# A change to a kernel

A Trainium2 kernel in raw Bass. Each change is traced through the code before it is run; then its result is given, and at the end why.

## The inputs

The reference program's inputs, by name, type and shape:

~~~text
L0_attn_x: float32 [16, 512, 256]
L0_attn_wq: float32 [256, 256]
L0_attn_bq: float32 [256]
L0_attn_wk: float32 [256, 256]
L0_attn_bk: float32 [256]
L0_attn_wv: float32 [256, 256]
L0_attn_bv: float32 [256]
L0_attn_wbeta: float32 [256, 16]
L0_attn_bbeta: float32 [16]
L0_attn_wo: float32 [256, 256]
L0_attn_bo: float32 [256]
L0_attn_w1: float32 [256, 1024]
L0_attn_b1: float32 [1024]
L0_attn_w2: float32 [1024, 256]
L0_attn_b2: float32 [256]
L0_attn_ln1_scale: float32 [256]
L0_attn_ln2_scale: float32 [256]
L0_ffn_weight: float32 [256, 256]
L0_ffn_disha: float32 [64, 256]
~~~

## The kernel

This version passes the check below. Parts that the changes do not touch are left out, as marked.

~~~python
from contextlib import ExitStack
import concourse.bass as bass
from concourse import mybir
F32 = mybir.dt.float32
F16 = mybir.dt.float16
ALU = mybir.AluOpType
ACT = mybir.ActivationFunctionType
P = 128
B, S, D, H, FF = 16, 512, 256, 16, 1024
E = D // H
C = 32
CHUNKS = S // C
G4 = 4
# ... lines 14 to 22 left out
RH = G4 // 2
# ... lines 24 to 27 left out
class Rota:
    def __init__(self, banks, filled, act_read, dve_read, phases, done):
# ... lines 30 to 33 left out
        for ph, fills in phases.items():
            counts = [[0, 0, 0] for _ in banks]
            for i, (name, kind) in enumerate(fills):
# ... lines 37 to 39 left out
                counts[b][1] += "A" in kind
# ... lines 41 to 43 left out
    def bank(self, name):
        return self.banks[self.at[name][1]]
    def count(self, name, which, p):
        ph, b, before, _, _ = self.at[name]
# ... lines 48 to 51 left out
    def on_free(self, name, p):
        _, b, _, last, _ = self.at[name]
        which = 1 if last[-1] == "A" else 2
# ... lines 55 to 67 left out
class Steps:
    def __init__(self):
        self.n = 0
    def one(self):
        self.n += 1
        return 1
def gated_delta_block(nc, A):
    x, out = A["L0_attn_x"], A["out"]
    ctx = ExitStack()
    with ctx:
        def sb(name, shape, dt=F32):
            return ctx.enter_context(nc.sbuf_tensor(name, shape, dt))
# ... lines 80 to 93 left out
        bias_in = sb("bias_in", [1, 2, D])
        bias_rows = sb("bias_rows", [1, 2, 2, D], F16)
        ones_row = sb("ones_row", [1, P], F16)
        wqkv = sb("wqkv", [P, 2, 3, KT, D], F16)
        wbeta = sb("wbeta", [P, 2, KT, P], F16)
        wo = sb("wo", [P, 2, KT, D], F16)
        w1 = sb("w1", [P, 2, KT, FF], F16)
        w2 = sb("w2", [P, 2, MT, D], F16)
        wffn = sb("wffn", [P, 2, KT, D], F16)
        xa = sb("xa", [P, G4, D])
# ... lines 104 to 138 left out
            blocks = flat[:, 0:HH * bw].rearrange("p (h z u n) -> p h z u n", h=HH, z=2, n=P)
            diag = flat[:, :].rearrange("p (h w) -> p h w", h=HH)[:, :, 0:bw].rearrange("p h (v n) -> p h v n", n=P)
            return flat, blocks, diag
# ... lines 142 to 148 stand in the diff
        hd = sb("hd", [P, 2, KT, B * C], F16)
        ge = sb("ge", [P, 2, 2, HN])
        gg = sb("gg", [P, 2, MT, HN], F16)
        mv2, sdy, rdy = sb("mv2", [P, G4, 2]), sb("sdy", [P, G4]), sb("rdy", [P, G4])
        bn6d = sb("bn6d", [P, G4, 6])
# ... lines 154 to 168 left out
        xd_loaded, lnx_ready, ssq_ready = sem("xd_loaded"), sem("lnx_ready"), sem("ssq_ready")
        sdr_ready, hs1_ready = sem("sdr_ready"), sem("hs1_ready")
        gl_ready, y_stats, sdy_ready = sem("gl_ready"), sem("y_stats"), sem("sdy_ready")
        hs2_ready, out_stored, xd_free = sem("hs2_ready"), sem("out_stored"), sem("xd_free")
        dve_step, pool_step = sem("dve_step"), sem("pool_step")
# ... lines 174 to 180 stand in the diff
        t_fills = [(f"TF{i}", "AV") for i in range(4)]
        d2_fills = [("w20", "V")] + [(f"w11{m}", "A") for m in range(4)] + [("w21", "V"), ("h20", "AV"), ("h21", "AV"),
                                                           ("ff0", "V"), ("ff1", "V")]
# ... lines 184 to 188 left out
        def before_cd(ph, c):
# ... lines 190 to 192 left out
            return [("D1", c + (ph == "D2")), ("T", min(t, CHUNKS) if type(t) is int else t), ("D2", c)]
        ra = rota("a", [ps[4], ps[5]], {"A": a_fills}, lambda ph, c: [("A", c)])
        rd = rota("d", [ps[6], ps[7]], {"D1": d1_fills, "T": t_fills, "D2": d2_fills}, before_cd)
        def tokens(ap, c, b):
            return ap.rearrange("(r b) t d -> b t r d", b=BG)[b, bass.ds(c * C, C), :, :]
        def mm3(out_, lh, rh, first, last=True, skip=False):
            passes = ((0, 0), (0, 1), (1, 0))
            for n, (a, b) in enumerate(passes):
                ins = nc.tensor.matmul(out_, lh(a), rh(b), start=first and n == 0,
                                       stop=last and n == 2, skip_group_check=skip)
# ... lines 203 to 206 left out
            return nc.tensor.matmul(out_[hp], in_, ident[hp, hp], start=True, stop=True)
        def sp_load_a(sp, c, first=False):
            if not first:
# ... lines 210 to 223 stand in the diff
            for h in range(2):
                n = f"hT{h}"
                pe.wait_ge(hs_ready, a * G4 + (h + 1) * RH)
                pe.wait_ge(*ra.on_free(n, a))
                for r in range(RH):
                    for t in range(KT):
                        s = (r * KT + t) * P
                        ins = nc.tensor.transpose(ra.bank(n)[:, s:s + P],
                                                  xa[:, h * RH + r, t * P:(t + 1) * P], ident[:, :])
# ... lines 233 to 245 left out
        def pe_beta(pe, a):
            pe.wait_ge(*ra.on_free("beta", a))
            for t in range(KT):
                ins = mm3(ra.bank("beta")[:, :], lambda z: wbeta[:, z, t, :], lambda z: hf[:, z, t, :],
                          t == 0, t == KT - 1)
            ins.then_inc(ra.filled("beta"), 1)
# ... lines 252 to 260 left out
        def pe_norms_back(pe, a):
            for g in range(KT):
                n = f"kr{g}"
                pe.wait_ge(rn_ready, a * KT + g + 1)
                pe.wait_ge(*ra.on_free(n, a))
                for r in range(G4):
                    ins = nc.tensor.transpose(ra.bank(n)[:, r * P:(r + 1) * P], ksq[:, g, r * P:(r + 1) * P],
                                              ident[:, :])
                ins.then_inc(ra.filled(n), 1)
        def pe_gram(pe, a, r):
            pe.wait_ge(kblk_ready, a * G4 + r + 1)
            for g in range(KT):
                n = f"G{r}{g}"
                pe.wait_ge(*ra.on_free(n, a))
                for b in range(BG):
                    u = g * BG + b
                    ins = mm3(ra.bank(n)[:, b * P:(b + 1) * P],
                              lambda z: kblk[:, z, u, :, :].rearrange("p q t -> p (q t)"),
                              lambda z: kqm[:, z, u, :, :, :].rearrange("p h a t -> p (h a t)"), True)
                ins.then_inc(ra.filled(n), 1)
# ... lines 281 to 321 left out
        def pe_u(pe, c, r):
# ... lines 323 to 334 left out
        def pe_s_and_o(pe, c, k, r):
# ... lines 336 to 355 left out
        def pe_out_proj(pe, d):
            for h in range(2):
                n = f"x1{h}"
                pe.wait_ge(o_ready, d * G4 + (h + 1) * RH)
                pe.wait_ge(*rd.on_free(n, d))
                for r in range(RH):
                    add_row(rd.bank(n)[:, r * D:(r + 1) * D], 0)
                    for t in range(KT):
                        ins = mm3(rd.bank(n)[:, r * D:(r + 1) * D], lambda z: of[:, z, h * RH + r, t, :],
                                  lambda z: wo[:, z, t, :], False, t == KT - 1)
                ins.then_inc(rd.filled(n), 1)
        def pe_turn_d(pe, d, tag, ready):
            for h in range(2):
                n = f"{tag}{h}"
                pe.wait_ge(ready, d * G4 + (h + 1) * RH)
                pe.wait_ge(*rd.on_free(n, d))
                for r in range(RH):
                    for t in range(KT):
                        s = (r * KT + t) * P
                        ins = nc.tensor.transpose(rd.bank(n)[:, s:s + P], x1[:, h * RH + r, t * P:(t + 1) * P],
                                                  ident[:, :])
                ins.then_inc(rd.filled(n), 1)
        def pe_w1(pe, d, h, fills):
            pe.wait_ge(*rd.on_dve(f"h1{h}", d))
# ... lines 380 to 388 left out
        def pe_w2(pe, d, h, r):
# ... lines 390 to 393 left out
            add_row(rd.bank(n)[:, r * D:(r + 1) * D], 1)
            for m in range(MT):
                ins = mm3(rd.bank(n)[:, r * D:(r + 1) * D], lambda z: gg[:, z, m, r * P:(r + 1) * P],
                          lambda z: w2[:, z, m, :], False, m == MT - 1)
            if r == RH - 1:
                ins.then_inc(rd.filled(n), 1)
        def pe_ffn(pe, d):
            for h in range(2):
                n = f"ff{h}"
                pe.wait_ge(*rd.on_dve(f"h2{h}", d))
                pe.wait_ge(*rd.on_free(n, d))
                for r in range(RH):
                    s = (h * RH + r) * P
                    for t in range(KT):
                        ins = mm3(rd.bank(n)[:, r * D:(r + 1) * D], lambda z: hd[:, z, t, s:s + P],
                                  lambda z: wffn[:, z, t, :], t == 0, t == KT - 1)
                ins.then_inc(rd.filled(n), 1)
        def pe_chunk(pe, c, k, t=True, a=True, d=True):
# ... lines 412 to 432 stand in the diff
            pe_ksqs(pe, c, k, 0)
            if d:
                pe_w2(pe, c - 1, 0, 0)
            pe_u(pe, c, 0)
            if d:
                pe_w2(pe, c - 1, 0, 1)
            pe_s_and_o(pe, c, k, 0)
            pe_ksqs(pe, c, k, 1)
            if d:
                pe_w1(pe, c - 1, 1, [0, 1])
            pe_u(pe, c, 1)
            if d:
                pe_w1(pe, c - 1, 1, [2, 3])
            pe_s_and_o(pe, c, k, 1)
# ... lines 447 to 449 left out
            pe_u(pe, c, 2)
            if d:
# ... lines 452 to 465 stand in the diff
            return tile[:, z, :, h * HN:(h + 1) * HN].rearrange("p t (r n) -> p t r n", r=RH)
        def act_norm1(act, a):
            act.wait_ge(stats_ready, a + 1)
            nc.scalar.activation(sd1[:, :], mv[:, :, 1], ACT.Sqrt, bias=eps_ln[:, 0:1]).then_inc(sd1_ready, 1)
# ... lines 470 to 478 left out
        def act_keys(act, a):
            act.wait_ge(kn_split, a)
            for g in range(KT):
                n = f"k{g}"
                bias = qkv_bias[:, 0, g:g + 1]
                act.wait_ge(*ra.on_filled(n, a))
                nc.scalar.activation(kraw[:, g, :], ra.bank(n)[:, :], ACT.Identity, bias=bias)
                nc.scalar.activation(ksq[:, g, :], ra.bank(n)[:, :], ACT.Square,
                                     bias=bias).then_inc(ra.act_read(n), 1)
        def act_queries(act, a, k):
            for g in range(KT):
                n = f"q{g}"
                act.wait_ge(*ra.on_filled(n, a))
                nc.scalar.activation(kq[:, 0, k, 1, g, :], ra.bank(n)[:, :], ACT.Identity,
                                     bias=qkv_bias[:, 1, g:g + 1]).then_inc(ra.act_read(n), 1)
# ... lines 494 to 498 left out
        def act_values(act, a, k):
            for g in range(KT):
                n = f"v{g}"
                act.wait_ge(*ra.on_filled(n, a))
                nc.scalar.activation(vf[:, k, g, :], ra.bank(n)[:, :], ACT.Identity,
                                     bias=qkv_bias[:, 2, g:g + 1]).then_inc(ra.act_read(n), 1)
        def act_beta(act, a):
            act.wait_ge(*ra.on_filled("beta", a))
            act.wait_ge(beta_ready, a)
            nc.scalar.activation(beta_f[:, :], ra.bank("beta")[:, :], ACT.Tanh, bias=beta_bias[:, 0:1],
                                 scale=0.5).then_inc(ra.act_read("beta"), 1)
        def act_keys_high(act, a, k):
            for g in range(KT):
                act.wait_ge(*ra.on_dve(f"kr{g}", a))
                nc.scalar.activation(kq[:, 0, k, 0, g, :], kraw[:, g, :], ACT.Copy).then_inc(knhi_ready, 1)
        def act_gram(act, a, r):
            for g in range(KT):
                n = f"G{r}{g}"
                act.wait_ge(*ra.on_filled(n, a))
                src = ra.bank(n)[:, :].rearrange("p (b h s) -> p b h s", b=BG, h=HH)[:, :, :, 0:C]
                dst = gram.rearrange("p (b g h) i -> p b g h i", b=B, g=KT)
                nc.scalar.activation(dst[:, r * BG:(r + 1) * BG, g, :, :], src,
                                     ACT.Copy).then_inc(ra.act_read(n), 1)
        def act_p_high(act, a, k, r):
            act.wait_ge(*ra.on_dve(f"G{r}0", a))
            act.wait_ge(*ra.on_dve(f"G{r}1", a))
            nc.scalar.activation(p_part(0, k, r), ptmp[:, :, :, :], ACT.Copy).then_inc(phi_ready, 1)
# ... lines 526 to 537 left out
        def act_state(act, c):
            act.wait_ge(ds_done, c * G4)
            nc.scalar.activation(st[:, 0, :], state[:, :], ACT.Copy).then_inc(sh_ready, 1)
# ... lines 541 to 547 left out
        def act_t_blocks(act, c, r):
            act.wait_ge(u_filled, c * G4 + r)
            if r == 0:
                act.wait_ge(*rd.on_act("TF3", c))
            for q in range(Q4):
                ins = nc.scalar.activation(tblk[:, 0, :, q, :], tt[:, 0, r * UN:(r + 1) * UN, :], ACT.Copy,
                                           scale=quad_col[:, q:q + 1])
            ins.then_inc(thi_ready, 1)
# ... lines 556 to 558 left out
        def act_u(act, c, r):
            act.wait_ge(u_filled, c * G4 + r + 1)
            nc.scalar.activation(uc[:, r % 2, 0, :], ubank[:, 0:UN * E], ACT.Copy).then_inc(uh_ready, 1)
        def act_o(act, c, r, d):
            act.wait_ge(o_filled, c * G4 + r + 1)
            if d:
                act.wait_ge(*rd.on_filled(f"x1{r // RH}", c - 1))
            src = xbank[r % 2][:, :].rearrange("p (b g s) -> p g b s", b=BG, g=KT)[:, :, :, C:2 * C]
            dst = of[:, 0, r, :, :].rearrange("p g (b t) -> p g b t", b=BG)
            nc.scalar.activation(dst, src, ACT.Copy).then_inc(oh_ready, 1)
# ... lines 569 to 575 stand in the diff
            for r in range(G4):
                act.wait_ge(*rd.on_dve(f"x1{r // RH}", d))
                nc.scalar.activation(ge[:, r // 2, r % 2, :], x1[:, r, :], ACT.Square,
                                     accum_out=ssq[:, r:r + 1]).then_inc(ssq_ready, 1)
            act.wait_ge(ssq_ready, (d + 1) * G4)
            nc.scalar.activation(sdr[:, :], ssq[:, :], ACT.Sqrt, bias=eps_rms[:, 0:1],
                                 scale=1.0 / D).then_inc(sdr_ready, 1)
        def act_turned_d(act, d, tag):
            for h in range(2):
                n = f"{tag}{h}"
                act.wait_ge(*rd.on_filled(n, d))
                nc.scalar.activation(col_halves(hd, 0, h), row_halves(rd.bank(n)),
                                     ACT.Copy).then_inc(rd.act_read(n), 1)
        def act_gelu(act, d, h, fills):
            for m2 in fills:
# ... lines 591 to 594 left out
                for j in range(2):
                    m = m2 * 2 + j
                    nc.scalar.activation(ge[:, m2 % 2, j, :], rd.bank(n)[:, j * HN:(j + 1) * HN],
                                         ACT.Gelu_apprx_tanh, bias=b1_cols[:, m:m + 1])
                    ins = nc.scalar.activation(gg[:, 0, m, :], rd.bank(n)[:, j * HN:(j + 1) * HN],
                                               ACT.Gelu_apprx_tanh, bias=b1_cols[:, m:m + 1])
                ins.then_inc(rd.act_read(n), 1)
        def act_norm_y(act, d):
# ... lines 603 to 630 stand in the diff
            act_t_blocks(act, c, 0)
            act_r(act, c, 0)
            act_u(act, c, 0)
            act_t_blocks(act, c, 1)
            act_o(act, c, 0, d)
            act_r(act, c, 1)
            if d:
                act_gelu(act, c - 1, 1, [0, 1])
            act_u(act, c, 1)
            act_t_blocks(act, c, 2)
            if d:
# ... lines 642 to 662 stand in the diff
            V.tensor_copy(rsd[:, k, :], rstd[:, :])
            V.scalar_tensor_tensor(out=nmr[:, k, :], in0=mv[:, :, 0], scalar=-1.0, in1=rstd[:, :],
                                   op0=ALU.mult, op1=ALU.mult).then_inc(dve_step, own.one())
            dve.wait_ge(dve_step, own.n)
        def dve_norm1(dve, a):
            dve.wait_ge(x_loaded, a * (16 * BG) + 16 * BG)
            for r in range(G4):
                V.bn_stats(bn6[:, r, :], xa[:, r, :]).then_inc(dve_step, own.one())
# ... lines 671 to 674 left out
        def dve_norm2(dve, a):
            dve.wait_ge(sd1_ready, a + 1)
            V.reciprocal(rstd[:, :], sd1[:, :]).then_inc(dve_step, own.one())
            dve.wait_ge(dve_step, own.n)
            V.tensor_tensor(ms[:, :], mv[:, :, 1], rstd[:, :], ALU.mult).then_inc(dve_step, own.one())
            dve.wait_ge(dve_step, own.n)
            V.tensor_tensor(ms[:, :], ms[:, :], rstd[:, :], ALU.mult).then_inc(dve_step, own.one())
            dve.wait_ge(dve_step, own.n)
            V.tensor_scalar(ms[:, :], ms[:, :], EPS_RMS, None, ALU.add).then_inc(ms_ready, 1)
        def dve_norm3(dve, a):
            dve.wait_ge(sd2_ready, a + 1)
            V.reciprocal(rr[:, :], sd2[:, :]).then_inc(dve_step, own.one())
            dve.wait_ge(dve_step, own.n)
            V.tensor_tensor(rr[:, :], rr[:, :], rstd[:, :], ALU.mult).then_inc(dve_step, own.one())
            dve.wait_ge(dve_step, own.n)
            for r in range(G4):
                V.tensor_scalar(xa[:, r, :], xa[:, r, :], mv[:, r, 0:1], rr[:, r:r + 1],
                                ALU.subtract, ALU.mult).then_inc(hs_ready, 1)
# ... lines 693 to 698 left out
        def dve_queries(dve, a, k):
            for g in range(KT):
                n = f"q{g}"
                dve.wait_ge(*ra.on_act(n, a))
                V.scalar_tensor_tensor(out=kq[:, 1, k, 1, g, :], in0=ra.bank(n)[:, :],
                                       scalar=qkv_bias[:, 1, g:g + 1], in1=kq[:, 0, k, 1, g, :],
                                       op0=ALU.add, op1=ALU.subtract).then_inc(ra.dve_read(n), 1)
        def dve_norms(dve, a):
            for g in range(KT):
                dve.wait_ge(*ra.on_act(f"ks{g}", a))
            V.tensor_scalar(sdk[:, :, :], sdk[:, :, :], EPS_K, None, ALU.add).then_inc(dve_step, own.one())
            dve.wait_ge(dve_step, own.n)
            V.reciprocal(rnk[:, :, :], sdk[:, :, :]).then_inc(dve_step, own.one())
            dve.wait_ge(dve_step, own.n)
            for g in range(KT):
                dst = ksq[:, g, :].rearrange("p (h e) -> p h e", e=E)
                V.tensor_copy(dst, rnk[:, g, :].unsqueeze(2).to_broadcast([P, G4 * 8, E])).then_inc(rn_ready, 1)
        def dve_beta(dve, a):
            dve.wait_ge(*ra.on_act("beta", a))
            V.tensor_scalar(beta_f[:, :], beta_f[:, :], 0.5, 0.5, ALU.mult, ALU.add).then_inc(dve_step, own.one())
            dve.wait_ge(dve_step, own.n)
            V.transpose(beta_t[:, :, :].rearrange("p b t -> p (b t)"), beta_f[:, :]).then_inc(dve_step, own.one())
            dve.wait_ge(dve_step, own.n)
            V.tensor_copy(beta_j[:, :].rearrange("p (b g) -> p b g", g=KT * HH),
                          beta_t[:, :, 0:KT * HH]).then_inc(beta_ready, 1)
        def dve_keys(dve, a):
            for g in range(KT):
                n = f"kr{g}"
                dve.wait_ge(*ra.on_filled(n, a))
                V.tensor_tensor(kraw[:, g, :], kraw[:, g, :], ra.bank(n)[:, :], ALU.mult).then_inc(ra.dve_read(n), 1)
        def dve_keys_low(dve, a, k):
            dve.wait_ge(knhi_ready, a * KT + KT)
            V.tensor_tensor(kq[:, 1, k, 0, :, :], kraw[:, :, :], kq[:, 0, k, 0, :, :],
                            ALU.subtract).then_inc(kn_split, 1)
            dve.wait_ge(kn_split, a + 1)
        def dve_key_blocks(dve, a, k, r, first=False):
# ... lines 735 to 746 left out
        def dve_p_mask(dve, a, r):
            dve.wait_ge(p_ready, a * G4 + r)
            for g in range(KT):
                n = f"G{r}{g}"
                dve.wait_ge(*ra.on_act(n, a))
                src = ra.bank(n)[:, :].rearrange("p (u s) -> p u s", s=2 * C)[:, :, C:2 * C]
                V.tensor_tensor(ptmp[:, g, :, :], src, causal[:, :].unsqueeze(1).to_broadcast([P, BG * HH, C]),
                                ALU.mult).then_inc(ra.dve_read(n), 1)
        def dve_p_low(dve, a, k, r):
            dve.wait_ge(phi_ready, a * G4 + r + 1)
            V.tensor_tensor(p_part(1, k, r), ptmp[:, :, :, :], p_part(0, k, r), ALU.subtract).then_inc(p_ready, 1)
        def dve_state(dve, c):
            dve.wait_ge(sh_ready, c + 1)
            V.tensor_tensor(st[:, 1, :], state[:, :], st[:, 0, :], ALU.subtract).then_inc(dve_step, own.one())
# ... lines 761 to 786 left out
        def dve_r(dve, c, k, r):
# ... lines 788 to 790 left out
            V.tensor_tensor(rf[:, :, :].rearrange("p (b g) t -> p b g t", b=BG), val, src,
                            ALU.subtract).then_inc(dve_step, own.one())
# ... lines 793 to 799 left out
        def dve_kj(dve, c, k, r):
            dve.wait_ge(ds_done, c * G4 + r)
            for z in range(2):
                V.transpose(kj[:, z, :, :].rearrange("p (g b) t -> p g (b t)", g=KT),
                            kq[:, z, k, 0, :, r * P:(r + 1) * P]).then_inc(dve_step, own.one())
# ... lines 805 to 809 left out
        def dve_u(dve, c, r):
            dve.wait_ge(uh_ready, c * G4 + r + 1)
            V.tensor_tensor(uc[:, r % 2, 1, :], ubank[:, 0:UN * E], uc[:, r % 2, 0, :],
                            ALU.subtract).then_inc(dve_step, own.one())
            dve.wait_ge(o_filled, c * G4 + r)
            dve.wait_ge(dve_step, own.n)
            src = uc[:, r % 2, :, :].rearrange("p z (u h d) -> p h (z u) d", h=HH, d=E)
            for q in range(Q4):
                ins = V.tensor_scalar(ub_diag[:, :, :, q * C:q * C + E], src, quad_col[:, q:q + 1], None, ALU.mult)
            ins.then_inc(ublk_ready, 1)
# ... lines 820 to 824 left out
        def dve_x1(dve, d):
            dve.wait_ge(lnx_ready, d + 1)
            for h in range(2):
                n = f"x1{h}"
                dve.wait_ge(*rd.on_filled(n, d))
# ... lines 830 to 839 stand in the diff
        def dve_turned_d(dve, d, tag):
            for h in range(2):
                n = f"{tag}{h}"
                dve.wait_ge(*rd.on_act(n, d))
                V.tensor_tensor(col_halves(hd, 1, h), row_halves(rd.bank(n)), col_halves(hd, 0, h),
                                ALU.subtract).then_inc(rd.dve_read(n), 1)
        def dve_gelu(dve, d, h, fills):
            for m2 in fills:
                dve.wait_ge(*rd.on_act(f"w1{h}{m2}", d))
# ... lines 849 to 881 stand in the diff
            dve_norm2(dve, a)
            dve_norm3(dve, a)
            dve_keep_norm(dve, k)
# ... lines 885 to 892 stand in the diff
                dve_p_mask(dve, a, r)
# ... lines 894 to 930 stand in the diff
            dve_r_low(dve, c, 0)
            dve_s_blocks(dve, c, 1)
# ... lines 933 to 939 stand in the diff
            dve_r_low(dve, c, 1)
            dve_s_blocks(dve, c, 2)
            if d:
                dve_gelu(dve, l, 1, [0, 1])
            dve_u(dve, c, 1)
            dve_t_blocks(dve, c, 2)
            if d:
                dve_gelu(dve, l, 1, [2, 3])
# ... lines 948 to 950 left out
            dve_r_low(dve, c, 2)
            dve_s_blocks(dve, c, 3)
# ... lines 953 to 980 stand in the diff
                pool.wait_ge(*rd.on_filled("TF2", a - 1))
                pool.wait_ge(*rd.on_filled("TF3", a - 1))
# ... lines 983 to 986 left out
            g.tensor_tensor(al[:, :, :, :], al[:, :, :, :], beta_i.unsqueeze(3).to_broadcast([P, C, Q2, C]),
                            ALU.mult).then_inc(pool_step, pown.one())
            g.memset(tl[:, :, :, :].rearrange("p i q m -> p (i q m)"), 0.0).then_inc(pool_step, pown.one())
# ... lines 990 to 994 left out
            ins.then_inc(pool_step, pown.one())
            pool.wait_ge(pool_step, pown.n)
            for j in range(C - 1):
# ... lines 998 to 1000 left out
                g.tensor_tensor(tmp, al[:, j + 1:C, :, j:j + 1].to_broadcast(shape),
                                tl[:, j:j + 1, :, 0:cols].to_broadcast(shape), ALU.mult).then_inc(pool_step, pown.one())
                pool.wait_ge(pool_step, pown.n)
                dst = tl[:, j + 1:C, :, 0:cols]
                last = g.tensor_tensor(dst, dst, tmp, ALU.subtract)
                if j == C - 2:
                    last.then_inc(inv_ready, 1)
                else:
                    last.then_inc(pool_step, pown.one())
# ... lines 1010 to 1012 left out
        w2_in = stage_a[:, KT * FF:KT * FF + MT * D].rearrange("p (t n) -> p t n", t=MT)
        sq_in = stage_t[:, 0:6 * KT * D].rearrange("p (w t n) -> p w t n", w=6, t=KT)
        dish = stage_t[:, 3072:3072 + D]
# ... lines 1016 to 1019 left out
        loads = [(w1_in, rows(A["L0_attn_w1"])), (w2_in, rows(A["L0_attn_w2"])),
                 (sq_in[:, 0], rows(A["L0_attn_wk"])), (sq_in[:, 1], rows(A["L0_attn_wq"])),
                 (sq_in[:, 2], rows(A["L0_attn_wv"])), (sq_in[:, 3], rows(A["L0_attn_wo"])),
                 (sq_in[:, 4], rows(A["L0_ffn_weight"])), (wb_in, rows(A["L0_attn_wbeta"])),
                 (dish[0:R64, :], A["L0_ffn_disha"]), (dish[R64:P, :], A["L0_ffn_disha"]),
                 (ln_cols[:, 0, :], A["L0_attn_ln1_scale"].rearrange("(t p) -> p t", p=P)),
                 (ln_cols[:, 1, :], A["L0_attn_ln2_scale"].rearrange("(t p) -> p t", p=P)),
                 (b1_cols[:, :], A["L0_attn_b1"].rearrange("(t p) -> p t", p=P)),
                 (bias_in[:, 0, :], A["L0_attn_bo"].rearrange("(a n) -> a n", a=1)),
                 (bias_in[:, 1, :], A["L0_attn_b2"].rearrange("(a n) -> a n", a=1))]
        for i, w in enumerate(("bk", "bq", "bv")):
            loads.append((qkv_bias[:, i, :], A[f"L0_attn_{w}"].rearrange("(t p) -> p t", p=P)))
        bb = A["L0_attn_bbeta"].rearrange("(g q h a) -> g q h a", g=KT, q=Q4, a=1)
# ... lines 1033 to 1035 left out
        def _(sp):
            for dst, src in loads:
                sp.dma_start(dst, src, allow_slow_non_contiguous=True).then_inc(w_loaded, 16)
            sp.wait_ge(setup_pool, 1)
            for dst, src in late:
# ... lines 1041 to 1057 stand in the diff
            g.memset(beta_bias[:, :], 0.0).then_inc(setup_pool, 1)
            for t in (ident, quad_col, head_col, causal):
                t2 = t[:, :] if len(t.shape) == 2 else t[:, :, :]
# ... lines 1061 to 1065 left out
            ins.then_inc(pool_step, pown.one())
            pool.wait_ge(pool_step, pown.n)
            g.affine_select(out=ident[:, :], in_=ident[:, :], compare_op=ALU.not_equal, fill=1.0, base=0,
                                 pattern=[[-1, P]], channel_multiplier=1).then_inc(pool_step, pown.one())
            pool.wait_ge(pool_step, pown.n)
            hc = head_col[:, :, :].rearrange("p q h -> p (q h)")
            g.affine_select(out=hc, in_=hc, compare_op=ALU.is_ge, fill=0.0, base=0,
                                 pattern=[[-E, 8]], channel_multiplier=1).then_inc(pool_step, pown.one())
            pool.wait_ge(pool_step, pown.n)
            g.affine_select(out=hc, in_=hc, compare_op=ALU.is_ge, fill=0.0, base=E - 1,
                                 pattern=[[E, 8]], channel_multiplier=-1).then_inc(pool_step, pown.one())
            pool.wait_ge(pool_step, pown.n)
            g.affine_select(out=quad_col[:, :], in_=quad_col[:, :], compare_op=ALU.is_ge, fill=0.0, base=0,
                                 pattern=[[-C, Q4]], channel_multiplier=1).then_inc(pool_step, pown.one())
            pool.wait_ge(pool_step, pown.n)
            g.affine_select(out=quad_col[:, :], in_=quad_col[:, :], compare_op=ALU.is_ge, fill=0.0,
                                 base=C - 1, pattern=[[C, Q4]], channel_multiplier=-1).then_inc(pool_step, pown.one())
            pool.wait_ge(pool_step, pown.n)
            for q in range(Q4):
                c = causal[q * C:(q + 1) * C, :]
                g.affine_select(out=c, in_=c, compare_op=ALU.is_ge, fill=0.0, base=0,
                                     pattern=[[1, C]], channel_multiplier=-1).then_inc(pool_step, pown.one())
                pool.wait_ge(pool_step, pown.n)
            g.tensor_tensor(par_col[:, :], head_col[:, 0, :], head_col[:, 1, :], ALU.add).then_inc(pool_step, pown.one())
            for q in range(2, Q4):
                pool.wait_ge(pool_step, pown.n)
                g.tensor_tensor(par_col[:, :], par_col[:, :], head_col[:, q, :],
                                ALU.add).then_inc(pool_step, pown.one())
# ... lines 1094 to 1107 left out
            with pool.Fori(1, CHUNKS // 2) as p:
# ... lines 1109 to 1114 left out
        def _(act):
# ... lines 1116 to 1130 left out
            act_values(act, 0, 0)
            act_beta(act, 0)
            act_keys_high(act, 0, 0)
            for r in range(G4):
                act_gram(act, 0, r)
                act_p_high(act, 0, 0, r)
# ... lines 1137 to 1141 left out
            with act.Fori(1, CHUNKS // 2 - 1) as p:
                act_chunk(act, p * 2 - 1, 1)
                act_chunk(act, p * 2, 0)
            act_chunk(act, CHUNKS - 3, 1)
            act_chunk(act, CHUNKS - 2, 0, t=False)
            act_chunk(act, CHUNKS - 1, 1, t=False, a=False)
            last = CHUNKS - 1
            act_layer_norm(act, last, 1)
            act_squares(act, last)
            act_turned_d(act, last, "h1")
            act_gelu(act, last, 0, range(4))
            act_gelu(act, last, 1, range(4))
            act_norm_y(act, last)
            act_turned_d(act, last, "h2")
        @block.tensor
        def _(pe):
# ... lines 1158 to 1166 left out
            pe.wait_ge(setup_dve, 3)
            pe_turn(pe, 0)
            pe_project(pe, 0, "k")
# ... lines 1170 to 1177 stand in the diff
            pe_turn(pe, 1)
            pe_chunk(pe, 0, 0, d=False)
            with pe.Fori(1, CHUNKS // 2 - 1) as p:
                pe_chunk(pe, p * 2 - 1, 1)
                pe_chunk(pe, p * 2, 0)
            pe_chunk(pe, CHUNKS - 3, 1)
            pe_chunk(pe, CHUNKS - 2, 0, t=False)
            pe_chunk(pe, CHUNKS - 1, 1, t=False, a=False)
            last = CHUNKS - 1
            pe_out_proj(pe, last)
            pe_turn_d(pe, last, "h1", hs1_ready)
            for h in range(2):
                pe_w1(pe, last, h, range(4))
                pe_w2(pe, last, h, 0)
                pe_w2(pe, last, h, 1)
            pe_turn_d(pe, last, "h2", hs2_ready)
            pe_ffn(pe, last)
        @block.vector
        def _(dve):
# ... lines 1197 to 1199 left out
            V.memset(wb_pad.rearrange("p t h -> p (t h)"), 0.0).then_inc(dve_step, own.one())
# ... lines 1201 to 1212 left out
            for t in range(KT):
                ins = V.tensor_tensor(sq_in[:, 5, t, :], ps[4][:, t * D:(t + 1) * D], dish, ALU.add)
# ... lines 1215 to 1226 left out
            dve_norm2(dve, 1)
            dve_norm3(dve, 1)
# ... lines 1229 to 1233 left out
            with dve.Fori(1, CHUNKS // 2 - 1) as p:
# ... lines 1235 to 1238 left out
                own.n = 0
            dve_chunk(dve, CHUNKS - 3, 1)
            dve_chunk(dve, CHUNKS - 2, 0, t=False)
# ... lines 1242 to 1257 stand in the diff
def kernel(**inputs):
    import numpy as _np
# ... lines 1260 to 1272 left out
~~~

## The check

Each version is built for the chip and then run in the instruction-level simulator with its race detector on. The run must end, and the outputs must be finite and agree with the reference within bounds. A version can fail by a data race, a semaphore race, a deadlock, NaN or inf, wrong values, a read of memory that it has not written, or a refusal by the build. The simulator fills memory that was never written with NaN and refuses most reads of bytes that still belong to an earlier tile.

## Change 1, to the kernel above

~~~diff
--- before.py
+++ after.py
@@ -142,7 +142,7 @@
         kjb_flat, kjb, kjb_diag = head_blocks("kjb")
         ub_flat, ub, ub_diag = head_blocks("ub")
         of = sb("of", [P, 2, G4, KT, P], F16)
-        xd = sb("xd", [P, G4, D])
+        xd = sb("xd", [P, 2, G4, D])
         rsd, nmr = sb("rsd", [P, 2, G4]), sb("nmr", [P, 2, G4])
         x1 = sb("x1", [P, G4, D])
         ssq, sdr, rdr = sb("ssq", [P, G4]), sb("sdr", [P, G4]), sb("rdr", [P, G4])
@@ -174,7 +174,7 @@
         pe_passed = sem("pe_passed")
         own, pown = Steps(), Steps()
         a_fills = [("hT0", "AV"), ("hT1", "AV"), ("k0", "A"), ("k1", "A"), ("q0", "AV"), ("q1", "AV"),
-                   ("ks0", "A"), ("ks1", "A"), ("v0", "A"), ("v1", "A"), ("beta", "A"), ("kr0", "V"), ("kr1", "V")]
+                   ("ks0", "A"), ("ks1", "A"), ("v0", "A"), ("v1", "A"), ("kr0", "V"), ("kr1", "V"), ("beta", "A")]
         a_fills += [(f"G{r}{g}", "AV") for r in range(G4) for g in range(KT)]
         a_fills += [(f"LA{i}", "A") for i in range(4)] + [("LB", "A")]
         d1_fills = [("x10", "V"), ("x11", "V"), ("h10", "AV"), ("h11", "AV")] + [(f"w10{m}", "A") for m in range(4)]
@@ -210,14 +210,14 @@
                 sp.wait_ge(*ra.on_filled("hT1", c - 1))
             for b in range(BG):
                 sp.dma_start(xa[b * C:(b + 1) * C, :, :], tokens(x, c, b)).then_inc(x_loaded, 16)
-        def sp_load_d(sp, d):
+        def sp_load_d(sp, d, k):
             for b in range(BG):
-                sp.dma_start(xd[b * C:(b + 1) * C, :, :], tokens(x, d, b)).then_inc(xd_loaded, 16)
-        def sp_store(sp, d):
+                sp.dma_start(xd[b * C:(b + 1) * C, k, :, :], tokens(x, d, b)).then_inc(xd_loaded, 16)
+        def sp_store(sp, d, k):
             sp.wait_ge(*rd.on_dve("ff0", d))
             sp.wait_ge(*rd.on_dve("ff1", d))
             for b in range(BG):
-                sp.dma_start(tokens(out, d, b), xd[b * C:(b + 1) * C, :, :]).then_inc(out_stored, 16)
+                sp.dma_start(tokens(out, d, b), xd[b * C:(b + 1) * C, k, :, :]).then_inc(out_stored, 16)
             sp.wait_ge(out_stored, d * (16 * BG) + 16 * BG)
             sp.sem_inc(xd_free, 1)
         def pe_turn(pe, a):
@@ -412,21 +412,26 @@
             if a:
                 pe_project(pe, c + 1, "k")
                 pe_project(pe, c + 1, "q")
-            if d:
-                pe_out_proj(pe, c - 1)
-            if a:
                 pe_norms(pe, c + 1)
                 pe_project(pe, c + 1, "v")
+                pe_norms_back(pe, c + 1)
                 pe_beta(pe, c + 1)
             if d:
+                pe_out_proj(pe, c - 1)
+            if a:
+                pe_gram(pe, c + 1, 0)
+                pe_gram(pe, c + 1, 1)
+            if d:
                 pe_turn_d(pe, c - 1, "h1", hs1_ready)
-            if a:
-                pe_norms_back(pe, c + 1)
-            for r in range(G4):
-                if a:
-                    pe_gram(pe, c + 1, r)
-                if d:
-                    pe_w1(pe, c - 1, 0, [r])
+                pe_w1(pe, c - 1, 0, [0])
+            if a:
+                pe_gram(pe, c + 1, 2)
+            if d:
+                pe_w1(pe, c - 1, 0, [1])
+            if a:
+                pe_gram(pe, c + 1, 3)
+            if d:
+                pe_w1(pe, c - 1, 0, [2, 3])
             if a:
                 pe_lanes(pe, c + 1)
             pe_t(pe, c)
@@ -452,14 +457,14 @@
                 pe_w2(pe, c - 1, 1, 1)
             pe_s_and_o(pe, c, k, 2)
             pe_ksqs(pe, c, k, 3)
-            if d:
-                pe_turn_d(pe, c - 1, "h2", hs2_ready)
-            pe_u(pe, c, 3)
             if t:
                 pe_turn(pe, c + 2)
+            pe_u(pe, c, 3)
+            if d:
+                pe_turn_d(pe, c - 1, "h2", hs2_ready)
+            pe_s_and_o(pe, c, k, 3)
             if d:
                 pe_ffn(pe, c - 1)
-            pe_s_and_o(pe, c, k, 3)
         def row_halves(bank):
             return bank[:, :].rearrange("p (r t n) -> p t r n", r=RH, t=KT)
         def col_halves(tile, z, h):
@@ -569,7 +574,7 @@
         def act_layer_norm(act, d, k):
             act.wait_ge(xd_loaded, d * (16 * BG) + 16 * BG)
             for r in range(G4):
-                ins = nc.scalar.activation(x1[:, r, :], xd[:, r, :], ACT.Identity, bias=nmr[:, k, r:r + 1],
+                ins = nc.scalar.activation(x1[:, r, :], xd[:, k, r, :], ACT.Identity, bias=nmr[:, k, r:r + 1],
                                            scale=rsd[:, k, r:r + 1])
             ins.then_inc(lnx_ready, 1)
         def act_squares(act, d):
@@ -603,28 +608,38 @@
             act.wait_ge(y_stats, d + 1)
             nc.scalar.activation(sdy[:, :], mv2[:, :, 1], ACT.Sqrt, bias=eps_ln[:, 0:1]).then_inc(sdy_ready, 1)
         def act_chunk(act, c, k, t=True, a=True, d=True):
-            act_state(act, c)
+            if d:
+                act_layer_norm(act, c - 1, 1 - k)
             if a:
                 act_keys(act, c + 1)
                 act_queries(act, c + 1, 1 - k)
                 act_norms(act, c + 1)
-            if d:
-                act_layer_norm(act, c - 1, 1 - k)
+                act_values(act, c + 1, 1 - k)
+                act_keys_high(act, c + 1, 1 - k)
+            if d:
                 act_squares(act, c - 1)
             if a:
-                act_values(act, c + 1, 1 - k)
                 act_beta(act, c + 1)
+                act_gram(act, c + 1, 0)
+                act_p_high(act, c + 1, 1 - k, 0)
+                act_gram(act, c + 1, 1)
             if d:
                 act_turned_d(act, c - 1, "h1")
             if a:
-                act_keys_high(act, c + 1, 1 - k)
-            for r in range(G4):
-                if a:
-                    act_gram(act, c + 1, r)
-                if d:
-                    act_gelu(act, c - 1, 0, [r])
-                if a:
-                    act_p_high(act, c + 1, 1 - k, r)
+                act_p_high(act, c + 1, 1 - k, 1)
+            if d:
+                act_gelu(act, c - 1, 0, [0])
+            if a:
+                act_gram(act, c + 1, 2)
+                act_p_high(act, c + 1, 1 - k, 2)
+            if d:
+                act_gelu(act, c - 1, 0, [1])
+            if a:
+                act_gram(act, c + 1, 3)
+                act_p_high(act, c + 1, 1 - k, 3)
+            if d:
+                act_gelu(act, c - 1, 0, [2, 3])
+            act_state(act, c)
             if a:
                 act_lanes(act, c + 1)
             act_t(act, c)
@@ -642,21 +657,21 @@
                 act_gelu(act, c - 1, 1, [2, 3])
             act_o(act, c, 1, d)
             act_r(act, c, 2)
-            act_u(act, c, 2)
-            act_t_blocks(act, c, 3)
             if t:
                 act_norm1(act, c + 2)
-            if d:
-                act_norm_y(act, c - 1)
+            act_u(act, c, 2)
             if t:
                 act_norm2(act, c + 2)
+            act_t_blocks(act, c, 3)
+            if d:
+                act_norm_y(act, c - 1)
             act_o(act, c, 2, d)
             act_r(act, c, 3)
-            if d:
-                act_turned_d(act, c - 1, "h2")
-            act_u(act, c, 3)
             if t:
                 act_turned(act, c + 2)
+            act_u(act, c, 3)
+            if d:
+                act_turned_d(act, c - 1, "h2")
             act_o(act, c, 3, d)
         V = nc.vector
         def dve_keep_norm(dve, k):
@@ -830,10 +845,10 @@
                 rs = slice(h * RH, (h + 1) * RH)
                 V.tensor_tensor(x1[:, rs, :], rd.bank(n)[:, :].rearrange("p (r d) -> p r d", r=RH), x1[:, rs, :],
                                 ALU.add).then_inc(rd.dve_read(n), 1)
-        def dve_rms(dve, d):
+        def dve_rms(dve, d, k):
             dve.wait_ge(sdr_ready, d + 1)
             V.reciprocal(rdr[:, :], sdr[:, :]).then_inc(dve_step, own.one())
-            V.tensor_tensor(xd[:, :, :], xd[:, :, :], x1[:, :, :], ALU.add).then_inc(dve_step, own.one())
+            V.tensor_tensor(xd[:, k, :, :], xd[:, k, :, :], x1[:, :, :], ALU.add).then_inc(dve_step, own.one())
             dve.wait_ge(dve_step, own.n)
             for r in range(G4):
                 V.tensor_scalar(x1[:, r, :], x1[:, r, :], rdr[:, r:r + 1], None, ALU.mult).then_inc(hs1_ready, 1)
@@ -849,33 +864,33 @@
                 ms2 = slice(m2 * 2, m2 * 2 + 2)
                 V.tensor_tensor(gg[:, 1, ms2, :], ge[:, m2 % 2, :, :], gg[:, 0, ms2, :],
                                 ALU.subtract).then_inc(gl_ready, 1)
-        def dve_y(dve, d, h):
+        def dve_y(dve, d, k, h):
             n = f"w2{h}"
             dve.wait_ge(*rd.on_filled(n, d))
             rs = slice(h * RH, (h + 1) * RH)
-            V.tensor_tensor(xd[:, rs, :], rd.bank(n)[:, :].rearrange("p (r d) -> p r d", r=RH), xd[:, rs, :],
+            V.tensor_tensor(xd[:, k, rs, :], rd.bank(n)[:, :].rearrange("p (r d) -> p r d", r=RH), xd[:, k, rs, :],
                             ALU.add).then_inc(rd.dve_read(n), 1)
             dve.wait_ge(*rd.on_dve(n, d))
             for r in range(h * RH, (h + 1) * RH):
-                V.bn_stats(bn6d[:, r, :], xd[:, r, :]).then_inc(dve_step, own.one())
+                V.bn_stats(bn6d[:, r, :], xd[:, k, r, :]).then_inc(dve_step, own.one())
         def dve_y_stats(dve, d):
             dve.wait_ge(dve_step, own.n)
             for r in range(G4):
                 ins = V.bn_aggr(mv2[:, r, :], bn6d[:, r, :])
             ins.then_inc(y_stats, 1)
-        def dve_y_norm(dve, d):
+        def dve_y_norm(dve, d, k):
             dve.wait_ge(sdy_ready, d + 1)
             V.reciprocal(rdy[:, :], sdy[:, :]).then_inc(dve_step, own.one())
             dve.wait_ge(dve_step, own.n)
             for r in range(G4):
-                V.tensor_scalar(x1[:, r, :], xd[:, r, :], mv2[:, r, 0:1], rdy[:, r:r + 1],
+                V.tensor_scalar(x1[:, r, :], xd[:, k, r, :], mv2[:, r, 0:1], rdy[:, r:r + 1],
                                 ALU.subtract, ALU.mult).then_inc(hs2_ready, 1)
-        def dve_out(dve, d):
+        def dve_out(dve, d, k):
             for h in range(2):
                 n = f"ff{h}"
                 dve.wait_ge(*rd.on_filled(n, d))
                 rs = slice(h * RH, (h + 1) * RH)
-                V.tensor_tensor(xd[:, rs, :], rd.bank(n)[:, :].rearrange("p (r d) -> p r d", r=RH), xd[:, rs, :],
+                V.tensor_tensor(xd[:, k, rs, :], rd.bank(n)[:, :].rearrange("p (r d) -> p r d", r=RH), xd[:, k, rs, :],
                                 ALU.add).then_inc(rd.dve_read(n), 1)
         def dve_a(dve, a, k, first=False):
             dve_norm1(dve, a)
@@ -885,8 +900,8 @@
             dve_turned(dve, a)
             dve_queries(dve, a, k)
             dve_norms(dve, a)
+            dve_keys(dve, a)
             dve_beta(dve, a)
-            dve_keys(dve, a)
             dve_keys_low(dve, a, k)
             for r in range(G4):
                 dve_key_blocks(dve, a, k, r, first)
@@ -894,37 +909,47 @@
                 dve_p_low(dve, a, k, r)
         def dve_chunk(dve, c, k, t=True, a=True, d=True):
             n, l = c + 1, c - 1
+            if a:
+                dve_queries(dve, n, 1 - k)
+                dve_norms(dve, n)
+                dve_keys(dve, n)
+                dve_keys_low(dve, n, 1 - k)
+                dve_key_blocks(dve, n, 1 - k, 0)
+            if d:
+                dve_x1(dve, l)
+            if a:
+                if d:
+                    dve.wait_ge(lnx_ready, l + 1)
+                dve_keep_norm(dve, 1 - k)
+                dve_beta(dve, n)
+                dve_key_blocks(dve, n, 1 - k, 1)
+                dve_p_mask(dve, n, 0)
+            if d:
+                dve_rms(dve, l, 1 - k)
+            if a:
+                dve_p_low(dve, n, 1 - k, 0)
+                dve_key_blocks(dve, n, 1 - k, 2)
+                dve_p_mask(dve, n, 1)
+            if d:
+                dve_turned_d(dve, l, "h1")
+            if a:
+                dve_p_low(dve, n, 1 - k, 1)
+                dve_key_blocks(dve, n, 1 - k, 3)
+                dve_p_mask(dve, n, 2)
+            if d:
+                dve_gelu(dve, l, 0, [0])
+            if a:
+                dve_p_low(dve, n, 1 - k, 2)
+                dve_p_mask(dve, n, 3)
+            if d:
+                dve_gelu(dve, l, 0, [1])
+            if a:
+                dve_p_low(dve, n, 1 - k, 3)
+            if d:
+                dve_gelu(dve, l, 0, [2, 3])
             dve_state(dve, c)
             dve_s_blocks(dve, c, 0)
             dve_kj(dve, c, k, 0)
-            if a:
-                dve_queries(dve, n, 1 - k)
-            if d:
-                dve_x1(dve, l)
-            if a:
-                dve_norms(dve, n)
-                if d:
-                    dve.wait_ge(lnx_ready, l + 1)
-                dve_keep_norm(dve, 1 - k)
-            if d:
-                dve_rms(dve, l)
-            if a:
-                dve_keys(dve, n)
-                dve_beta(dve, n)
-            if d:
-                dve_turned_d(dve, l, "h1")
-            if a:
-                dve_keys_low(dve, n, 1 - k)
-                dve_key_blocks(dve, n, 1 - k, 0)
-            for r in range(G4):
-                if a:
-                    if r + 1 < G4:
-                        dve_key_blocks(dve, n, 1 - k, r + 1)
-                    dve_p_mask(dve, n, r)
-                if d:
-                    dve_gelu(dve, l, 0, [r])
-                if a:
-                    dve_p_low(dve, n, 1 - k, r)
             dve_t(dve, c)
             dve_t_blocks(dve, c, 0)
             dve_r(dve, c, k, 0)
@@ -933,7 +958,7 @@
             dve_u(dve, c, 0)
             dve_t_blocks(dve, c, 1)
             if d:
-                dve_y(dve, l, 0)
+                dve_y(dve, l, 1 - k, 0)
             dve_kj(dve, c, k, 1)
             dve_o(dve, c, 0)
             dve_r(dve, c, k, 1)
@@ -953,28 +978,28 @@
             if t:
                 dve_norm1(dve, c + 2)
             dve_u(dve, c, 2)
+            if t:
+                dve_norm2(dve, c + 2)
             dve_t_blocks(dve, c, 3)
             if d:
-                dve_y(dve, l, 1)
+                dve_y(dve, l, 1 - k, 1)
                 dve_y_stats(dve, l)
             if t:
-                dve_norm2(dve, c + 2)
+                dve_norm3(dve, c + 2)
             dve_kj(dve, c, k, 3)
             if d:
-                dve_y_norm(dve, l)
-            if t:
-                dve_norm3(dve, c + 2)
+                dve_y_norm(dve, l, 1 - k)
             dve_o(dve, c, 2)
             dve_r(dve, c, k, 3)
             dve_r_low(dve, c, 3)
-            if d:
-                dve_turned_d(dve, l, "h2")
-            dve_u(dve, c, 3)
             if t:
                 dve_turned(dve, c + 2)
-            if d:
-                dve_out(dve, l)
+            dve_u(dve, c, 3)
+            if d:
+                dve_turned_d(dve, l, "h2")
             dve_o(dve, c, 3)
+            if d:
+                dve_out(dve, l, 1 - k)
         def pool_inverse(pool, a, first=False):
             g = nc.gpsimd
             if not first:
@@ -1041,17 +1066,19 @@
                 sp.dma_start(dst, src).then_inc(w_loaded, 16)
             sp_load_a(sp, 0, True)
             sp_load_a(sp, 1)
+            sp_load_d(sp, 0, 0)
             sp_load_a(sp, 2)
             with sp.Fori(1, CHUNKS // 2 - 1) as p:
-                for c in (p * 2 - 1, p * 2):
-                    sp_load_d(sp, c - 1)
+                for c, k in ((p * 2 - 1, 1), (p * 2, 0)):
+                    sp_load_d(sp, c, k)
                     sp_load_a(sp, c + 2)
-                    sp_store(sp, c - 1)
+                    sp_store(sp, c - 1, 1 - k)
             for c in range(CHUNKS - 3, CHUNKS + 1):
-                sp_load_d(sp, c - 1)
+                if c < CHUNKS:
+                    sp_load_d(sp, c, c % 2)
                 if c + 2 < CHUNKS:
                     sp_load_a(sp, c + 2)
-                sp_store(sp, c - 1)
+                sp_store(sp, c - 1, 1 - c % 2)
         @block.gpsimd
         def _(pool):
             g = nc.gpsimd
@@ -1170,8 +1197,8 @@
             pe_project(pe, 0, "q")
             pe_norms(pe, 0)
             pe_project(pe, 0, "v")
+            pe_norms_back(pe, 0)
             pe_beta(pe, 0)
-            pe_norms_back(pe, 0)
             for r in range(G4):
                 pe_gram(pe, 0, r)
             pe_lanes(pe, 0)
@@ -1242,16 +1269,16 @@
             dve_chunk(dve, CHUNKS - 1, 1, t=False, a=False)
             last = CHUNKS - 1
             dve_x1(dve, last)
-            dve_rms(dve, last)
+            dve_rms(dve, last, 1)
             dve_turned_d(dve, last, "h1")
             dve_gelu(dve, last, 0, range(4))
-            dve_y(dve, last, 0)
+            dve_y(dve, last, 1, 0)
             dve_gelu(dve, last, 1, range(4))
-            dve_y(dve, last, 1)
+            dve_y(dve, last, 1, 1)
             dve_y_stats(dve, last)
-            dve_y_norm(dve, last)
+            dve_y_norm(dve, last, 1)
             dve_turned_d(dve, last, "h2")
-            dve_out(dve, last)
+            dve_out(dve, last, 1)
 _INS = ['L0_attn_x', 'L0_attn_wq', 'L0_attn_bq', 'L0_attn_wk', 'L0_attn_bk', 'L0_attn_wv', 'L0_attn_bv',
         'L0_attn_wbeta', 'L0_attn_bbeta', 'L0_attn_wo', 'L0_attn_bo', 'L0_attn_w1', 'L0_attn_b1', 'L0_attn_w2',
         'L0_attn_b2', 'L0_attn_ln1_scale', 'L0_attn_ln2_scale', 'L0_ffn_weight', 'L0_ffn_disha']
~~~

### Trace

1. The hunks, in order.
   - `xd` gains a slot dimension: `[P, 2, G4, D]`, from 4096 to 8192 bytes per partition.
   - `a_fills`: "beta" moves behind "kr0" and "kr1" (banks `ps[4]`, `ps[5]`).
   - `sp_load_d` and `sp_store` take slot `k`; semaphores `xd_loaded`, `out_stored`, `xd_free`.
   - `pe_chunk`: `pe_norms_back` before `pe_beta`, out projection later, grams and `pe_w1` reinterleaved; near the end `pe_turn`, `pe_u`, `pe_turn_d`, `pe_s_and_o`, `pe_ffn` change places.
   - `act_layer_norm` reads `xd[:, k, r, :]`; `act_chunk` runs it first, moves keys, values, grams and `act_state`, and reorders the tail.
   - `dve_rms`, `dve_y`, `dve_y_norm`, `dve_out` take `k`; `dve_a` swaps beta and keys; `dve_chunk` is reordered.
   - The SP block issues `sp_load_d(sp, 0, 0)` early, then loads chunk c beside the store of c-1.
   - PE prologue swaps beta and norms_back; the DVE epilogue passes slot 1.

2. Rotation of phase A. Does the new fill list match the PE order? Indices: v0 8, v1 9, kr0 10, kr1 11, beta 12, G00 13. With two alternating banks, kr0 follows v0, kr1 follows v1, beta follows kr0, G00 follows kr1 and G01 follows beta. PE writes v, kr, beta, gram in both prologue and chunk. The assignment lines inside `Rota` are left out, but list order and PE order agree.

3. Prologue deadlock? `pe_beta(pe, 0)` waits for the read of kr0, done by `dve_keys`. `dve_a` now runs `dve_keys` before `dve_beta`, so the read comes before DVE waits for beta. ACT does `act_values`, then `act_beta`, then `act_keys_high`; `dve_keys_low` comes after `dve_beta`. Nothing circular.

4. Chunk c=1 with a and d true, first half.
   - DVE runs queries, norms, keys. `act_keys_high` waits for DVE's kr reads and precedes `act_squares`; `dve_keys_low` waits for `knhi_ready` and gets it.
   - PE passes `pe_beta` and reaches `pe_out_proj`, which feeds `dve_x1`, then `act_squares`, then `act_beta`. G01 needs the beta read and `pe_gram(…, 0)` stands after the out projection. It closes.

5. Chunk c=1, grams.
   - G10 needs `dve_p_mask` 0, which needs `act_gram` 0. `dve_rms` needs `sdr_ready`, incremented earlier on ACT. PE's h1 turn needs `hs1_ready` from `dve_rms`.
   - ACT runs gram 1, h1 turn, p_high 1; DVE runs p_mask 1, turned_d h1, p_low 1. Then gelu 0, gram 2, p_high 2, gelu 1, gram 3, p_high 3 on ACT face p_mask 2, gelu 0, p_low 2, p_mask 3, gelu 1, p_low 3 on DVE. Each wait between these two queues points to an earlier step of the other queue. The waits in lines 591-594 and 735-746 are left out.

6. `act_state` after the gelus: its result is used by `dve_state`, also moved behind, and `pe_ksqs`, after `pe_t`. `act_lanes` follows it. No printed reader of `st` stands earlier in the chunk.

7. `act_layer_norm` first in the chunk writes `x1`. Could PE still be transposing `x1` for "h2" of the previous trip? `act_turned_d(act, c - 1, "h2")` at the preceding chunk's end waits for filled h20 and h21, incremented by PE's last transposes. Closed. The statistics slot `1 - k` is overwritten by `dve_keep_norm` only after `dve.wait_ge(lnx_ready, l + 1)`, retained.

8. Tail: `dve_turned` and `act_turned` for c+2 come before the c-1 h2 turn, as on PE; `pe_s_and_o(…, 3)` precedes `pe_ffn`, and `dve_o` precedes `dve_out`. Orders match.

9. Slots of `xd`. Chunk d uses slot d % 2: load 0 in 0, load 1 in 1, load 2 in 0. Load 2 is issued after `sp_store(sp, 0, 0)`, which ends in `sp.wait_ge(out_stored, d * (16 * BG) + 16 * BG)`. The memory of slot 0 is therefore free. At c=13..16 loads 13, 14, 15 happen and stores 12 to 15 use slots 0, 1, 0, 1; the epilogue's slot 1 fits chunk 15. Memory reuse holds.

10. Does the count on `xd_loaded` still identify a load? `sp_load_d` has no wait; each of its BG DMAs does `.then_inc(xd_loaded, 16)`. With P=128 and C=32, BG must be 4, so a load adds 64. `act_layer_norm` waits for `d * (16 * BG) + 16 * BG`: 64 for d=0, 128 for d=1.
    - Before the change, load c-1 was followed by `sp_store(sp, c - 1)`, whose ff waits depend on `act_layer_norm(c - 1)` having consumed it. Thus load c could not be issued until load c-1 had landed.
    - Now SP issues load 0, `sp_load_a(sp, 2)`, and in trip p=1 load 1. The printed gate in `sp_load_a` is on `hT1` of chunk 1, a PE transpose of `xa`, unrelated to `xd`. No wait on load 0's completion stands between.
    - Eight DMAs can be in flight on one semaphore. By its count alone, a wait for 64 could be met by, for instance, two DMAs of load 0 and two of load 1.

11. Does queue order on SP rescue it? The Trainium skill's DMA page says completion is not FIFO per issuing engine, and warns of exactly this: two DMAs in flight sharing one semaphore can satisfy a wait before the first has landed, so one semaphore is wanted per in-flight slot. Queue order alone does not order these two loads' increments.

12. A middle trip, c=6: load 6 is issued after `sp_store(sp, 4, 0)`, which follows `dve_out` of chunk 4 at the end of chunk 5. Load 5 was issued one trip earlier; its only waiter is `act_layer_norm(5)` in chunk 6, which nothing orders before load 6. The wait for 384 raises the same question. The last loads, 14 and 15, raise it again.

13. By contrast `x_loaded` is protected: `sp_load_a` waits for `hT1` of c-1, which depends on the landed data. `out_stored` is waited for in full inside each store.

14. Weighing: the reordered queues show no cycle, slot memory is reused behind waits, and the space growth is 4 KiB with the total not formable from the printed lines. The likely fault is the wait on `xd_loaded` in `act_layer_norm(0)`: no direct wait on load 0 stands before load 1 is issued, whatever the simulated timing. A semaphore race is expected; an unsafe read of `xd` would be its consequence.

Verdict before the run: it fails with a semaphore race (chance of passing: 12 in 100).

### Result

The version passed the check.

## Why change 1 passed

A near version deadlocked:

~~~text
DeadlockException: Deadlock detected!
simulate(): machine quiescent with 29 timeline(s) still parked — deadlock:
  core 0 I-1006: parked on SemWait { wait: SyncWait { sync_type: semaphore, id: 148, ant_name: Some("a_filled0"), wait_mode: sem_ge_imm, wait_value: Some(7), wait_reg: None }, receive_overhead_ns: 4 }
  core 0 I-11000: parked on SemWait { wait: SyncWait { sync_type: semaphore, id: 150, ant_name: Some("a_act_read0"), wait_mode: sem_ge_imm, wait_value: Some(6), wait_reg: None }, receive_overhead_ns: 7 }
[cut]
~~~

From that version to this one:

~~~diff
--- before.py
+++ after.py
@@ -901,6 +901,6 @@
             dve_queries(dve, a, k)
             dve_norms(dve, a)
+            dve_keys(dve, a)
             dve_beta(dve, a)
-            dve_keys(dve, a)
             dve_keys_low(dve, a, k)
             for r in range(G4):
~~~

The place that broke most easily is the prologue's beta step. `a_fills` now puts "beta" after "kr0" and "kr1", so with two alternating banks beta reuses kr0's bank. `pe_beta` waits for `ra.on_free("beta", a)`, met by the DVE read of kr0 in `dve_keys`. In this version `dve_keys(dve, a)` stands before `dve_beta(dve, a)`, so that read comes first.

The near version had the two lines the other way round. DVE stopped in `dve_beta` before it could read kr0, PE could not fill beta, and ACT waited for the fill. The counts fit. On the first bank beta is the seventh fill (hT0, k0, q0, ks0, v0, kr0, beta), the `a_filled0` wait for 7. It is the sixth ACT read, kr0 having none, the `a_act_read0` wait for 6. The first is likely I-1006 in `act_beta`, the second likely I-11000 in `dve_beta`; PE's entry is cut. The deciding rule comes from the code: a queue must do the read that frees a bank before it waits for that bank's next fill.

In `dve_chunk`, `dve_keys` likewise precedes `dve_beta`. The `xd_loaded` loads still have no direct wait between them, and the checker reported nothing about them.

The trace in hindsight. Step 14 went wrong. It turned the missing direct wait found in steps 10 to 12 into an expected report of a semaphore race, with only 12 in 100 left for a pass. The code reading stands: no printed wait on the completion of `sp_load_d(sp, 0, 0)` stands before the load of chunk 1, and both increment `xd_loaded`. What was assumed unchecked is that nothing else orders these loads' increments before the waits that count them. The pass shows that it did not report them; why is not shown. The skill page on DMA says completion is not FIFO per issuing engine, and the pass settles nothing about a chip; not run there. The printed code offered no certainty of a report, so a lower confidence was due.

Before the change, `sp_store(sp, c - 1)` after each load protected the count. Step 3 named the risk the near version met and closed it correctly.

To carry over. When a fill is moved behind another on the same bank in a rotation of banks, check that each consumer queue, in the prologue as well as the loop, reads the earlier fill before it waits for the later one. A skill-page hazard of DMAs sharing one semaphore is worth recording, but it is not by itself a forecast that the checker will report it.
